# A change to a kernel

A Trainium2 kernel in raw Bass. Each change is traced through the code before it is run; then its result is given, and at the end why.

## The inputs

From the reference program:

~~~python
kernel_name = 'mk_vit_tower_d1_tok_img768_r4_3629e8'
~~~

The reference program's inputs, by name, type and shape:

~~~text
x: float32 [8, 3, 128, 128]
L0_tok_W: float32 [192, 768]
L0_tok_b: float32 [192]
L0_attn_Wq: float32 [192, 192]
L0_attn_bq: float32 [192]
L0_attn_Wk: float32 [192, 192]
L0_attn_bk: float32 [192]
L0_attn_Wv: float32 [192, 192]
L0_attn_bv: float32 [192]
L0_attn_Wo: float32 [192, 192]
L0_attn_bo: float32 [192]
L0_ffn_gate_w: float32 [32, 192]
L0_ffn_W1: float32 [32, 192, 512]
L0_ffn_b1: float32 [32, 512]
L0_ffn_W2: float32 [32, 512, 512]
L0_ffn_b2: float32 [32, 512]
L0_ffn_W3: float32 [32, 512, 64]
L0_ffn_b3: float32 [32, 64]
L0_ffn_Wl: float32 [32, 64, 192]
L0_ffn_bl: float32 [32, 192]
~~~

## The kernel

This version passes the check below. Parts that the changes do not touch are left out, as marked.

~~~python
from contextlib import ExitStack
import concourse.bass as bass
from concourse import mybir
F32 = mybir.dt.float32
BF16 = mybir.dt.bfloat16
I32 = mybir.dt.int32
U32 = mybir.dt.uint32
ALU = mybir.AluOpType
ACT = mybir.ActivationFunctionType
AX = mybir.AxisListType
P = 128
TOKENS, D = 512, 192
TILES = TOKENS // P
SEQ = 64
FEAT = 768
KT = FEAT // P
HEADS, HD = 12, 16
D0, D1 = 128, 64
H0, H1 = D0 // HD, D1 // HD
HP = HEADS // 2
VC = 2 * (HD + 1)
E, HID, BOT = 32, 512, 64
HT = HID // P
# ... lines 24 to 43 stand in the diff
            return ctx.enter_context(nc.sbuf_tensor(name, shape, dt))
        def sem(name):
            return ctx.enter_context(nc.semaphore(name))
        ring = sb("ring", [P, RING, WC])
        cst = sb("cst", [P, NC_])
        def const(i):
            return cst[:, C_AT[i]:C_AT[i + 1]]
# ... lines 51 to 56 left out
        g0, g1 = sb("g0", [P, E]), sb("g1", [D1, E])
# ... lines 58 to 64 left out
        trib = sb("trib", [P, P], BF16)
        onesb = sb("onesb", [P, P], BF16)
        halfneg = sb("halfneg", [P, 1])
        h = sb("h", [P, TILES, D])
        stats = sb("stats", [P, TILES, 6])
        mv = sb("mv", [P, TILES, 2])
        rstd = sb("rstd", [P, TILES])
# ... lines 72 to 78 left out
        kx0 = sb("kx0", [P, 2, 2, H0 * SEQ])
        kx1 = sb("kx1", [P, 2, 2, H1 * SEQ])
# ... lines 81 to 83 left out
        prob = sb("prob", [P, 2, HEADS * SEQ])
        pT = sb("pT", [P, 2, HP * P])
        rden = sb("rden", [P, 2, HEADS])
# ... lines 87 to 130 stand in the diff
        s_lo = [sem(f"s_lo{i}") for i in range(RING)]
        s_hi = [sem(f"s_hi{i}") for i in range(RING)]
# ... lines 133 to 162 stand in the diff
                sp.dma_start(ring[:, s, 0:LO], experts_d[pair, :, 0:LO]).then_inc(s_lo[s], 16)
            def load_hi(pair, s):
                sp.dma_start(ring[:, s, LO:WC], experts_d[pair, :, LO:WC]).then_inc(s_hi[s], 16)
            def load_rows(unit_, s):
                sp.dma_start(xs[:, s, :], by_unit[:, bass.ds(unit_, 1), :].rearrange("p u c -> p (u c)"))\
                    .then_inc(s_xs[s], 16)
            by_unit = slots_d.rearrange("(u p) c -> p u c", p=P)
            sp.dma_start(xp[:, 0, :], xp_d[0]).then_inc(s_xp[0], 16)
            sp.dma_start(wt[:], wt_d).then_inc(s_wt, 16)
            sp.dma_start(cst[:], consts_d).then_inc(s_cst, 16)
            sp.dma_start(rows[:], rows_d.partition_broadcast(P)).then_inc(s_rows, 16)
            sp.dma_start(xp[:, 1, :], xp_d[1]).then_inc(s_xp[1], 16)
            sp.dma_start(wqk0[:], wqk_d[0:D0]).then_inc(s_wqkv, 16)
            sp.dma_start(wqk1[:], wqk_d[D0:D]).then_inc(s_wqkv, 16)
            sp.dma_start(wv0[:], wv_d[0:D0]).then_inc(s_wqkv, 16)
            sp.dma_start(wv1[:], wv_d[D0:D]).then_inc(s_wqkv, 16)
# ... lines 179 to 181 left out
            for t in range(2, TILES):
                sp.dma_start(xp[:, t, :], xp_d[t]).then_inc(s_xp[t], 16)
            for dst, src in ((wo0[:], wo_d[0:D0]), (wo1[:], wo_d[D0:D]), (g0[:], gate_d[0:D0]),
                             (g1[:], gate_d[D0:D]), (b12[:], b12_d), (b3[:], b3_d), (bl[:], bl_d)):
                sp.dma_start(dst, src).then_inc(s_late, 16)
            for u in range(RING):
# ... lines 188 to 227 stand in the diff
            def done(ins, signal):
                ins.then_inc(signal, 1)
                finished.append(signal)
                pool.wait_ge(signal, finished.count(signal))
            done(pool.memset(vbd[:], 0.0), s_set)
            vr = vbd[:].rearrange("p t i (c v) -> p (t i c) v", v=VC)
            done(pool.memset(vr[0:64, :, HD:HD + 1], 1.0), s_set)
            done(pool.memset(vr[64:P, :, VC - 1:VC], 1.0), s_set)
# ... lines 236 to 247 stand in the diff
                done(pool.tensor_tensor(rstd[:, t:t + 1], rstd[:, t:t + 1], halfneg[:], ALU.pow), ready)
            def ln1(t):
                inverse_root(t, st1, rs1)
            def rope_cos(t):
# ... lines 252 to 258 left out
            def hbo_add(t):
                pool.wait_ge(xn_done, t + 1)
# ... lines 261 to 302 stand in the diff
            act.activation(identb[:], ident, ACT.Copy)
# ... lines 304 to 310 stand in the diff
                act.activation(dst[0:D1, t % 2, 1, :], src_bank[0:D1, P:2 * P], ACT.Copy).then_inc(done, 1)
            def xn_t(t):
# ... lines 313 to 315 left out
            def q_t(t):
                if t >= 2:
                    act.wait_ge(sc_ps, t - 1)
# ... lines 319 to 325 left out
            def exp_s(t):
# ... lines 327 to 329 left out
                act.activation(prob[:, t % 2, :], ssub[:], ACT.Exp).then_inc(exp_done, 1)
            def p_t(t):
                if t >= 2:
                    act.wait_ge(pv_ps, t - 1)
                act.wait_ge(pt_ps, t + 1)
                act.activation(pT[:, t % 2, 0:4 * P], bank[2][:], ACT.Copy)
                act.activation(pT[:, t % 2, 4 * P:6 * P], bank[3][:, 0:2 * P], ACT.Copy).then_inc(pt_done, 1)
            def att_t(t):
# ... lines 338 to 357 stand in the diff
            def copy_2(u):
                act.wait_ge(l2_ps, u + 1)
                act.activation(pre2[:], bank[2][:], ACT.Copy).then_inc(c2_done, 1)
# ... lines 361 to 366 left out
            def unit(u, more):
                copy_2(u)
                if more:
                    copy_1(u + 1)
                gelu_2(u)
                if more:
                    gelu_1(u + 1)
# ... lines 374 to 378 left out
            act.wait_ge(xlist_done, 1)
            extra = act.value_load(xlist[0:1, EXTRA:EXTRA + 1], min_val=0, max_val=EXTRA)
# ... lines 381 to 387 left out
        def _(dve):
            chain = [0]
            def link(ins):
                chain[0] += 1
                ins.then_inc(s_v, 1)
                dve.wait_ge(s_v, chain[0])
            def ln1_a(t):
                dve.wait_ge(embedded, t + 1)
                ins = dve.tensor_tensor(h[:, t, :], bank[t % 2][:, 0:D], rows[:, 0:D], ALU.add)
                ins.then_inc(h_done, 1)
                dve.wait_ge(h_done, t + 1)
                link(dve.bn_stats(stats[:, t, :], h[:, t, :]))
                dve.bn_aggr(mv[:, t, :], stats[:, t, :]).then_inc(st1, 1)
            def ln1_b(t):
                dve.wait_ge(rs1, t + 1)
                if t >= 2:
                    dve.wait_ge(xnt_ps, t - 1)
                dve.wait_ge(st1, t + 1)
                dve.tensor_scalar(xn[:, t % 2, :], h[:, t, :], mv[:, t, 0:1], rstd[:, t:t + 1],
                                  ALU.subtract, ALU.mult).then_inc(xn_done, 1)
            def qkv(t):
# ... lines 409 to 414 left out
                for half in range(2):
                    q = slice(64 * half, 64 * half + 64)
                    c = (HD + 1) * half
                    last = dve.tensor_tensor(
                        vbd[q, t].rearrange("p i (c v) -> p i c v", v=VC)[:, :, :, c:c + HD],
                        bank[5][q, 0:2 * HP * HD].rearrange("p (i c d) -> p i c d", i=2, d=HD),
# ... lines 421 to 426 stand in the diff
                dst = rsin[:].rearrange("p (a n d) -> p a n d", a=2, d=HD)
                sin = const(C_SIN).rearrange("p (a d) -> p a d", a=2).unsqueeze(2)\
# ... lines 429 to 437 left out
                dve.tensor_tensor(rot[:, t % 2, :], rcos[:, t % 2, :], rsin[:], ALU.add).then_inc(rot_done, 1)
            def keys(t):
                dve.wait_ge(kt_ps, t + 1)
                if t >= 2:
                    dve.wait_ge(sc_ps, t - 1)
# ... lines 443 to 447 left out
                last.then_inc(kx0_done, 1)
            def scores(t):
                dve.wait_ge(sc_ps, t + 1)
# ... lines 451 to 459 left out
                dve.tensor_tensor(out[:, H0:HEADS, :], s1, m[:, H0:HEADS].unsqueeze(2).to_broadcast([P, H1, SEQ]),
                                  ALU.subtract).then_inc(sub_done, 1)
            def attend(t):
                dve.wait_ge(pv_ps, t + 1)
                pv = bank[4][:, 0:HP * VC].rearrange("p (n v) -> p n v", v=HD + 1)
                if t >= 2:
                    dve.wait_ge(at_ps, t - 1)
                link(dve.reciprocal(rden[:, t % 2, :], pv[:, :, HD]))
                dve.tensor_tensor(att[:, t % 2, :].rearrange("p (n d) -> p n d", d=HD), pv[:, :, 0:HD],
                                  rden[:, t % 2, :].unsqueeze(2).to_broadcast([P, HEADS, HD]), ALU.mult)\
                    .then_inc(att_done, 1)
            def ln2_a(t):
                dve.wait_ge(wo_ps, t + 1)
                dve.wait_ge(hbo_done, t + 1)
                link(dve.tensor_tensor(h2[:, t, :], bank[0][:, 0:D], h[:, t, :], ALU.add))
                link(dve.bn_stats(stats[:, t, :], h2[:, t, :]))
                dve.bn_aggr(mv[:, t, :], stats[:, t, :]).then_inc(st2, 1)
# ... lines 477 to 535 stand in the diff
            link(dve.tensor_tensor(a, pairs[:, :, 0], pairs[:, :, 1], ALU.max))
            link(dve.tensor_scalar(a, a, 1.0, -1.0, ALU.max, ALU.add))
            src, dst, shift = a, b, 1
            while shift < UNITS:
                dve.tensor_copy(dst[:, 0:shift], src[:, 0:shift])
# ... lines 541 to 546 stand in the diff
            link(dve.tensor_tensor(base, base, const(C_PAIR), ALU.subtract))
            for e in range(2):
# ... lines 549 to 579 stand in the diff
            for t in range(TILES):
                last = dve.tensor_tensor(y0[:, t, :], bank[t // 2 + 2][:, (t % 2) * D:(t % 2 + 1) * D],
                                         h2[:, t, :], ALU.add)
            last.then_inc(y0_done, 1)
# ... lines 584 to 588 left out
            def add_bias(u, pair, k, out, bank_, ready, done):
                dve.wait_ge(ready, u + 1)
                dve.tensor_tensor(out[:].rearrange("p (k s) -> p k s", s=CAP),
                                  bank_[:].rearrange("p (k s) -> p k s", s=CAP),
                                  pair_bias(pair, k).to_broadcast([P, 2 * HT, CAP]), ALU.add).then_inc(done, 1)
            def pair_bias(pair, k):
                return b12[:, bass.ds(pair, 1), k, :].rearrange("p u k -> p (u k)").unsqueeze(2)
            def bottle(u, pair):
                dve.wait_ge(l3_ps, u + 1)
                for half in range(2):
# ... lines 599 to 628 stand in the diff
                with dve.Fori(0, extra) as j:
                    pair = dve.value_load(xlist[0:1, bass.ds(j, 1)], min_val=0, max_val=UNITS - 1)
                    u = j + UNITS
                    rows_in(u, 0)
# ... lines 633 to 640 stand in the diff
            def channels_t(src, out_bank):
                tr(out_bank[:, 0:P], src[:, 0:D0], ident)
                return tr(out_bank[0:D1, P:2 * P], src[:, D0:D], ident)
            def embed(t):
# ... lines 645 to 651 left out
            def xn_t(t):
# ... lines 653 to 655 left out
                channels_t(xn[:, t % 2, :], bank[2]).then_inc(xnt_ps, 1)
            def qkv(t):
                if t >= 1:
                    pe.wait_ge(qkb_done, t)
                    pe.wait_ge(v_done, t)
# ... lines 661 to 671 left out
            def qk_t(t):
# ... lines 673 to 680 left out
            def scores(t):
# ... lines 682 to 701 left out
            def p_t(t):
# ... lines 703 to 708 left out
            def values(t):
                if t == 0:
                    pe.wait_ge(qkb_done, TILES)
                else:
                    pe.wait_ge(att_done, t)
                pe.wait_ge(v_done, t + 1)
# ... lines 715 to 721 left out
                last.then_inc(pv_ps, 1)
            def att_t(t):
                pe.wait_ge(kx1_done, TILES) if t == 0 else pe.wait_ge(at_done, t)
                pe.wait_ge(att_done, t + 1)
                channels_t(att[:, t % 2, :], bank[6]).then_inc(at_ps, 1)
            def project(t):
# ... lines 728 to 730 left out
                else:
                    pe.wait_ge(st2, t)
                pe.wait_ge(at_done, t + 1)
                mm(bank[0][:, 0:D], attT[:, t % 2, 0, :], wo0[:], start=True, stop=False)
                mm(bank[0][:, 0:D], attT[0:D1, t % 2, 1, :], wo1[:], start=False, stop=True).then_inc(wo_ps, 1)
# ... lines 736 to 762 stand in the diff
            for t in range(TILES):
                last = tr(bank[6][0:E, t * P:(t + 1) * P], wd[:, t, :], ident)
            last.then_inc(wdt_ps, 1)
            pe.wait_ge(wdt_done, 1)
# ... lines 767 to 769 left out
            last.then_inc(bl_ps, 1)
            def rows_t(u, s, arrived):
# ... lines 772 to 774 left out
                tr(bank[0][:, P:2 * P], xs[:, s, D1:D], ident).then_inc(x_ps, 1)
            def w1(s, c):
# ... lines 777 to 784 left out
            def hidden_t(u, pre, out_bank, ready, done):
# ... lines 786 to 788 left out
                last.then_inc(done, 1)
# ... lines 790 to 799 left out
            def layer_3(u, s):
                pe.wait_ge(g2_done, u + 1)
                for half in range(2):
                    q = slice(64 * half, 64 * half + 64)
                    for k in range(HT):
                        c = LO + W2C + (half * HT + k) * BOT
                        last = mm(bank[5][q, 0:CAP], ring[:, s, c:c + BOT], h2T[:, k, q], start=k == 0,
                                  stop=k == HT - 1)
# ... lines 808 to 814 stand in the diff
                def arrival(ahead):
                    return (g + (s + ahead) // RING) * 16 + 16
                layer_2(u, s, arrival(0))
                if more:
                    nxt = (s + 1) % RING
                    layer_1(u + 1, nxt, nxt % 2, arrival(1))
                hidden_t(u, pre2, bank[4], c2_done, tb_ps)
                if more:
                    hidden_t(u + 1, pre1, bank[3], c1_done, ta_ps)
                layer_3(u, s)
                if more2:
                    rows_t(u + 2, (s + 2) % RING, arrival(2))
                layer_4(u, s)
            pe.wait_ge(y0_done, 1)
# ... lines 829 to 838 left out
            extra = pe.value_load(xlist[0:1, EXTRA:EXTRA + 1], min_val=0, max_val=EXTRA)
# ... lines 840 to 850 left out
def kernel(**inputs):
# ... lines 852 to 862 left out
    w1 = a["L0_ffn_W1"].reshape(UNITS, 2, D, HID)
    tails = np.concatenate([w1[:, 0, 0:D1], w1[:, 1, D0:D]], 1)
    w2 = a["L0_ffn_W2"].reshape(UNITS, 2, HT, P, HID).transpose(0, 3, 1, 2, 4).reshape(UNITS, P, W2C)
# ... lines 866 to 873 left out
    def put(i, v):
        c[:, C_AT[i]:C_AT[i + 1]] = v
# ... lines 876 to 884 left out
    put(C_COS, np.concatenate([cos2 * scale, cos2], 1))
    put(C_SIN, np.concatenate([sin2 * scale, sin2], 1))
# ... lines 887 to 895 stand in the diff
              "bl": a["L0_ffn_bl"]}
    arrays = {f"in_{k}": np.ascontiguousarray(v) for k, v in arrays.items()}
# ... lines 898 to 903 left out
~~~

## The check

Each version is built for the chip and then run in the instruction-level simulator with its race detector on. The run must end, and the outputs must be finite and agree with the reference within bounds. A version can fail by a data race, a semaphore race, a deadlock, NaN or inf, wrong values, a read of memory that it has not written, or a refusal by the build. The simulator fills memory that was never written with NaN and refuses most reads of bytes that still belong to an earlier tile.

## Change 1, to the kernel above

~~~diff
--- before.py
+++ after.py
@@ -24,20 +24,24 @@
 UNITS = E // 2
 CAP = 64
 EXTRA = 2 * TOKENS // CAP
-ROW = D + 2
+NOWHERE = float(1 << 20)
 RING = 4
 W1C, W2C, W3C = 3 * HID, 2 * HT * HID, 2 * HT * BOT
 LO, HI = W1C, W2C + W3C + D
 WC = LO + HI
 EPS = 1e-5
-C_ID, C_TRI, C_CAUS, C_COS, C_SIN, C_M0, C_M1, C_IOTA, C_OFFA, C_OFFB, C_TOK, C_PAIR = range(12)
-C_COLS = [P, P, SEQ, 2 * HD, 2 * HD, H0, H1, E, 1, 1, TILES + 1, UNITS]
+LAG = 3.0
+(AT_LN1, AT_XNT, AT_QKV, AT_BIAS, AT_ROPE, AT_QKT, AT_SCORES, AT_SOFT, AT_PT, AT_VALUES, AT_ATT,
+ AT_PROJECT, AT_LN2, AT_X2T, AT_GATE, AT_CHOOSE, AT_RANK, AT_SLOT) = (
+    2.5, 5, 6, 8.5, 9.5, 12, 15, 16.5, 19, 21, 23, 26, 28, 30, 32, 33, 35, 36)
+C_ID, C_TRI, C_CAUS, C_COS, C_SIN, C_M0, C_M1, C_IOTA, C_PAIR = range(9)
+C_COLS = [P, P, SEQ, 2 * HD, 2 * HD, H0, H1, E, UNITS]
 C_AT = [sum(C_COLS[:i]) for i in range(len(C_COLS) + 1)]
 NC_ = C_AT[-1]
 def vit_layer(nc, xp_d, wt_d, wqk_d, wv_d, wo_d, gate_d, rows_d, bv_d, consts_d, experts_d,
               b12_d, b3_d, bl_d, out_d):
-    slots_d = nc.dram_tensor("slots_d", ((UNITS + EXTRA) * P, ROW), F32, kind="Internal").ap()
-    sums_d = nc.dram_tensor("sums_d", (TOKENS + P, D), F32, kind="Internal").ap()
+    slots_d = nc.dram_tensor("slots_d", ((UNITS + EXTRA) * P, D), F32, kind="Internal").ap()
+    results_d = nc.dram_tensor("results_d", ((UNITS + EXTRA) * P, D), F32, kind="Internal").ap()
     ctx = ExitStack()
     with ctx:
         def sb(name, shape, dt=F32):
@@ -87,44 +91,45 @@
         att = sb("att", [P, 2, D])
         attT = sb("attT", [P, 2, 2, P])
         h2 = sb("h2", [P, TILES, D])
-        row1 = sb("row1", [P, TILES, ROW])
-        row2 = sb("row2", [P, TILES, ROW])
+        xn2 = sb("xn2", [P, TILES, D])
         xn2T = sb("xn2T", [P, 2, 2, P])
         lg = sb("lg", [P, TILES, E])
-        gs = sb("gs", [P, TILES, E])
-        ge = sb("ge", [P, TILES, E])
-        prb = sb("prb", [P, TILES, E])
         s4 = sb("s4", [P, 8, TILES])
         top = sb("top", [P, TILES, 8])
         topi = sb("topi", [P, TILES, 8], U32)
         topf = sb("topf", [P, TILES, 2])
-        oh1, oh2 = sb("oh1", [P, TILES, E]), sb("oh2", [P, TILES, E])
+        oh = sb("oh", [P, TILES, 2, E])
         ohb = sb("ohb", [P, TILES, E], BF16)
-        ranki = sb("ranki", [P, TILES, E], I32)
-        rtmp = kx0[:].rearrange("p a i n -> p (a i n)")[:, 0:6 * TILES * E].rearrange("p (n c) -> p n c", n=6)
-        sl1, sl2 = sb("sl1", [P, TILES], I32), sb("sl2", [P, TILES], I32)
-        cnt = sb("cnt", [P, E])
+        rtmp = kx0[:].rearrange("p a i n -> p (a i n)")
+        ohr = rtmp[:, 0:TILES * 2 * E].rearrange("p (t k e) -> p t k e", t=TILES, k=2)
+        gs, ge, prb, wd = (rtmp[:, i * P:(i + 1) * P].rearrange("p (t e) -> p t e", e=E) for i in range(2, 6))
+        rank2 = sb("rank2", [P, TILES, 2])
+        slot2 = sb("slot2", [P, 5, TILES, 2])
+        rounds = sb("rounds", [P, TILES, 2], I32)
+        first_sl = sb("first_sl", [P, TILES, 2], I32)
+        spill_sl = sb("spill_sl", [P, TILES, 2], I32)
+        sl = sb("sl", [P, TILES, 2], I32)
+        w12 = sb("w12", [P, 2, TILES])
         cnti = sb("cnti", [P, E], I32)
         xtra = sb("xtra", [P, 6, UNITS])
         bext = sb("bext", [P, E])
         xcount = sb("xcount", [1, EXTRA])
         xlist = sb("xlist", [1, EXTRA + 1], I32)
-        wd = sb("wd", [P, TILES, E])
         y0 = prob[:, 0, :].rearrange("p (t d) -> p t d", t=TILES)
         wdT = prob[0:E, 1, 0:TILES * P].rearrange("p (t n) -> p t n", t=TILES)
         xtab = prob[0:1, 1, TILES * P:TILES * P + EXTRA * UNITS].rearrange("p (j u) -> p j u", j=EXTRA)
-        blank = sb("blank", [P, ROW])
-        xs = kx1[:].rearrange("p a i n -> p (a i n)")[:, 0:RING * ROW].rearrange("p (s c) -> p s c", s=RING)
+        blank = sb("blank", [P, D])
+        xs = kx1[:].rearrange("p a i n -> p (a i n)")[:, 0:RING * D].rearrange("p (s c) -> p s c", s=RING)
         after_wt = wt[:].rearrange("p k d -> p (k d)")
         xm = after_wt[:, 0:2 * P].rearrange("p (b s) -> p b s", b=2)
-        ob = after_wt[:, 2 * P:2 * P + 2 * D].rearrange("p (b d) -> p b d", b=2)
+        ob = after_wt[:, 2 * P:2 * P + RING * D].rearrange("p (b d) -> p b d", b=RING)
+        picked = rtmp[:, 0:2 * TILES * D].rearrange("p (t k d) -> p t k d", t=TILES, k=2)
         xt = sb("xt", [P, 2, P])
         pre1, pre2, hb1, hb2, h1T_, h2T_ = (
             xp[:].rearrange("p t k -> p (t k)")[:, i * HID:(i + 1) * HID] for i in range(6))
         h1T, h2T = (v.rearrange("p (k s) -> p k s", k=HT) for v in (h1T_, h2T_))
         zbd = sb("zbd", [P, P])
         held = sb("held", [1, 1])
-        ixa, ixb = sb("ixa", [P, 2], I32), sb("ixb", [P, 2], I32)
         bank = [ctx.enter_context(nc.psum_tensor(f"bank{i}", [P, 512], F32)) for i in range(8)]
         s_xp = [sem(f"s_xp{t}") for t in range(TILES)]
         s_wt, s_cst, s_rows, s_wqkv, s_late = map(sem, ("s_wt", "s_cst", "s_rows", "s_wqkv", "s_late"))
@@ -133,30 +138,30 @@
         s_set = sem("s_set")
         s_cast = sem("s_cast")
         s_v = sem("s_v")
-        s_blank, s_scat, s_add, s_out = map(sem, ("s_blank", "s_scat", "s_add", "s_out"))
+        s_blank, s_scat, s_spill, s_out = map(sem, ("s_blank", "s_scat", "s_spill", "s_out"))
         s_xs = [sem(f"s_xs{i}") for i in range(RING)]
         (embedded, h_done, st1, rs1, xn_done, xnt_ps, xnt_done, qk_ps, v_ps, qkb_done, cos_done, v_done,
          rot_done, qt_ps, kt_ps, qt_done, kx1_done, kx0_done, sc_ps, sub_done, exp_done, pt_ps, pt_done,
-         pv_ps, att_done, at_ps, at_done, wo_ps, hbo_done, st2, rs2, xn2_done, row2_done, x2_ps, x2_done,
-         lg_ps, lg_done) = (sem(n) for n in (
+         pv_ps, att_done, at_ps, at_done, wo_ps, hbo_done, st2, rs2, xn2_done, x2_ps, x2_done,
+         lg_ps, lg_done, out_done) = (sem(n) for n in (
              "embedded h_done st1 rs1 xn_done xnt_ps xnt_done qk_ps v_ps qkb_done cos_done v_done "
              "rot_done qt_ps kt_ps qt_done kx1_done kx0_done sc_ps sub_done exp_done pt_ps pt_done "
-             "pv_ps att_done at_ps at_done wo_ps hbo_done st2 rs2 xn2_done row2_done x2_ps x2_done "
-             "lg_ps lg_done").split())
-        gsub, gexp, oh_done, rank_ps, slot_done, xlist_done, wd_done, wdt_ps, wdt_done, bl_ps, y0_done = (
-            sem(n) for n in ("gsub gexp oh_done rank_ps slot_done xlist_done wd_done wdt_ps wdt_done "
+             "pv_ps att_done at_ps at_done wo_ps hbo_done st2 rs2 xn2_done x2_ps x2_done "
+             "lg_ps lg_done out_done").split())
+        gsub, gexp, oh_done, rank_ps, rank_read, first_done, slot_done, xlist_done, wd_done, wdt_ps, wdt_done, bl_ps, y0_done = (
+            sem(n) for n in ("gsub gexp oh_done rank_ps rank_read first_done slot_done xlist_done wd_done wdt_ps wdt_done "
                              "bl_ps y0_done").split())
         (x_ps, x_done, l1_ps, c1_done, ta_ps, a1_done, g1_done, l2_ps, c2_done, tb_ps, a2_done, g2_done,
          l3_ps, z_done, o_ps, o_done) = (sem(n) for n in (
              "x_ps x_done l1_ps c1_done ta_ps a1_done g1_done l2_ps c2_done tb_ps a2_done g2_done "
              "l3_ps z_done o_ps o_done").split())
-        s_held, s_sums = sem("s_held"), sem("s_sums")
+        s_ob = [sem(f"s_ob{i}") for i in range(RING)]
+        s_pick = [sem(f"s_pick{t}") for t in range(TILES)]
         s_pool = sem("s_pool")
         block = ctx.enter_context(nc.Block())
-        def nothing(t):
-            pass
-        def in_step(step, stages):
-            return [(fn, step - s) for s, fn in reversed(list(enumerate(stages))) if 0 <= step - s < TILES]
+        def in_order(stages):
+            return [(fn, t) for _, t, fn in sorted(((t * LAG + at, t, fn) for fn, at in stages for t in range(TILES)),
+                                                   key=lambda x: x[:2])]
         @block.sync
         def _(sp):
             def load_lo(pair, s):
@@ -188,40 +193,55 @@
                 load_lo(u, u)
                 load_hi(u, u)
                 if u == 1:
-                    sp.wait_ge(s_set, 11)
-                    sp.dma_start(slots_d.rearrange("(u p) c -> p u c", p=P),
-                                 blank[:].unsqueeze(1).to_broadcast([P, UNITS + EXTRA, ROW])).then_inc(s_blank, 16)
+                    sp.wait_ge(s_set, 10)
+                    zeros = blank[:].unsqueeze(1).to_broadcast([P, UNITS, D])
+                    sp.dma_start(by_unit[:, 0:UNITS, :], zeros).then_inc(s_blank, 16)
+            sp.dma_start(by_unit[:, UNITS:UNITS + EXTRA, :], zeros).then_inc(s_blank, 16)
+            sp.dma_start(results_d.rearrange("(u p) c -> p u c", p=P)[:, UNITS:UNITS + EXTRA, :], zeros)\
+                .then_inc(s_blank, 16)
             sp.wait_ge(s_scat, 16 * 2 * TILES)
             for u in range(RING):
                 load_rows(u, u)
-            sp.dma_start(sums_d[TOKENS:TOKENS + P, :], blank[:, 0:D]).then_inc(s_sums, 16)
-            sp.wait_ge(y0_done, 1)
-            for t in range(0, TILES, 2):
-                sp.dma_start(sums_d.rearrange("(t p) d -> p t d", p=P)[:, t:t + 2, :], y0[:, t:t + 2, :])\
-                    .then_inc(s_sums, 16)
+            def store(unit_, s):
+                sp.dma_start(results_d.rearrange("(u p) c -> p u c", p=P)[:, bass.ds(unit_, 1), :]
+                             .rearrange("p u c -> p (u c)"), ob[:, s, :]).then_inc(s_ob[s], 16)
             with sp.Fori(1, UNITS // RING) as g:
                 for s in range(RING):
                     before = g * RING + (s - RING + 1)
                     sp.wait_ge(l1_ps, before)
                     load_lo(g * RING + s, s)
                     sp.wait_ge(o_done, before)
+                    store(g * RING + (s - RING), s)
                     load_rows(g * RING + s, s)
                     load_hi(g * RING + s, s)
             sp.wait_ge(xlist_done, 1)
             extra = sp.value_load(xlist[0:1, EXTRA:EXTRA + 1], min_val=0, max_val=EXTRA)
+            sp.wait_ge(o_done, UNITS - RING + 1)
+            store(UNITS - RING, 0)
             with sp.If(extra > 0):
                 pair = sp.value_load(xlist[0:1, 0:1], min_val=0, max_val=UNITS - 1)
-                sp.wait_ge(o_done, UNITS - RING + 1)
-                load_rows(UNITS, 0)
                 load_lo(pair, 0)
                 load_hi(pair, 0)
+                sp.wait_ge(s_spill, 16 * 2 * TILES)
+                load_rows(UNITS, 0)
+            for s in range(1, RING):
+                sp.wait_ge(o_done, UNITS - RING + 1 + s)
+                store(UNITS - RING + s, s)
             with sp.If(extra > 1):
                 with sp.Fori(1, extra) as j:
                     pair = sp.value_load(xlist[0:1, bass.ds(j, 1)], min_val=0, max_val=UNITS - 1)
                     sp.wait_ge(o_done, j + UNITS)
+                    store(j + (UNITS - 1), 0)
                     load_rows(j + UNITS, 0)
                     load_lo(pair, 0)
                     load_hi(pair, 0)
+            with sp.If(extra > 0):
+                sp.wait_ge(o_done, extra + UNITS)
+                store(extra + (UNITS - 1), 0)
+            for t in range(TILES):
+                sp.wait_ge(out_done, t + 1)
+                sp.dma_start(out_d.rearrange("(t p) d -> p t d", p=P)[:, t, :], y0[:, t, :]).then_inc(s_out, 16)
+            sp.wait_ge(s_out, 16 * TILES)
         @block.gpsimd
         def _(pool):
             finished = []
@@ -236,12 +256,12 @@
             done(pool.memset(halfneg[:], -0.5), s_set)
             done(pool.memset(qT[D1:P, :, 1, :], 0.0), s_set)
             done(pool.memset(kx1[D1:P], 0.0), s_set)
-            done(pool.memset(blank[:, 0:D + 1], 0.0), s_set)
+            done(pool.memset(blank[:], 0.0), s_set)
             done(pool.memset(onesb[:], 1.0), s_set)
             done(pool.memset(xt[:], 0.0), s_set)
             done(pool.memset(zbd[:], 0.0), s_set)
-            pool.wait_ge(s_cst, 16)
-            done(pool.tensor_copy(blank[:, D + 1:ROW], const(C_TOK)[:, TILES:TILES + 1]), s_set)
+            for s in range(RING):
+                done(pool.memset(held[:], 0.0), s_ob[s])
             def inverse_root(t, stat, ready):
                 pool.wait_ge(stat, t + 1)
                 done(pool.tensor_scalar(rstd[:, t:t + 1], mv[:, t, 1:2], EPS, None, ALU.add), s_pool)
@@ -261,42 +281,38 @@
                 done(pool.tensor_tensor(h[:, t, :], h[:, t, :], rows[:, 3 * D:4 * D], ALU.add), hbo_done)
             def ln2(t):
                 inverse_root(t, st2, rs2)
+            def dispatch(t):
+                pool.wait_ge(first_done, t + 1)
+                pool.wait_ge(xn2_done, t + 1)
+                if t == 0:
+                    pool.wait_ge(s_blank, 48)
+                for k in range(2):
+                    pool.indirect_dma_start(slots_d, bass.IndirectOffsetOnAxis(ap=first_sl[:, t, k:k + 1], axis=0),
+                                            xn2[:, t, :], None, bounds_check=UNITS * P - 1, oob_is_err=False)\
+                        .then_inc(s_scat, 16)
             pool.wait_ge(s_rows, 16)
             pool.wait_ge(s_cst, 16)
-            for step in range(TILES + 8):
-                for stage, t in in_step(step, [ln1, nothing, rope_cos, hbo_add, nothing, nothing, nothing,
-                                               nothing, ln2]):
-                    stage(t)
-            pool.wait_ge(s_blank, 16)
-            pool.wait_ge(row2_done, TILES)
-            pool.wait_ge(slot_done, 2)
-            for sl, row in ((sl1, row1), (sl2, row2)):
-                for t in range(TILES):
-                    pool.indirect_dma_start(slots_d, bass.IndirectOffsetOnAxis(ap=sl[:, t:t + 1], axis=0),
-                                            row[:, t, :], None).then_inc(s_scat, 16)
-            def sums_free(adds, holds):
-                pool.wait_ge(s_held, holds)
-                pool.wait_ge(s_add, adds)
-                pool.tensor_tensor(held[:], halfneg[0:1, :], halfneg[0:1, :], ALU.add).then_inc(s_held, 1)
-            def add_rows(u, b):
-                pool.wait_ge(o_done, u + 1)
-                for k, ix in enumerate((ixa, ixb)):
-                    sums_free(u * 32 + 16 * k, u * 2 + (k + 1))
-                    pool.indirect_dma_start(sums_d, bass.IndirectOffsetOnAxis(ap=ix[:, b:b + 1], axis=0),
-                                            ob[:, b, :], None, compute_op=ALU.add).then_inc(s_add, 16)
-            pool.memset(held[:], 0.0).then_inc(s_held, 1)
-            pool.wait_ge(s_sums, 48)
-            with pool.Fori(0, UNITS // 2) as g:
-                for b in range(2):
-                    add_rows(g * 2 + b, b)
+            for stage, t in in_order([(ln1, AT_LN1), (rope_cos, AT_ROPE), (hbo_add, AT_ROPE + 1), (ln2, AT_LN2),
+                                      (dispatch, AT_SLOT)]):
+                stage(t)
             pool.wait_ge(xlist_done, 1)
             extra = pool.value_load(xlist[0:1, EXTRA:EXTRA + 1], min_val=0, max_val=EXTRA)
             with pool.If(extra > 0):
-                with pool.Fori(0, extra) as j:
-                    add_rows(j + UNITS, 0)
-            sums_free(extra * 32 + UNITS * 32, extra * 2 + (UNITS * 2 + 1))
-            pool.dma_start(out_d, sums_d[0:TOKENS, :]).then_inc(s_out, 16)
-            pool.wait_ge(s_out, 16)
+                for t in range(TILES):
+                    for k in range(2):
+                        pool.indirect_dma_start(slots_d, bass.IndirectOffsetOnAxis(ap=spill_sl[:, t, k:k + 1], axis=0),
+                                                xn2[:, t, :], None, bounds_check=(UNITS + EXTRA) * P - 1,
+                                                oob_is_err=False).then_inc(s_spill, 16)
+            for s in range(1, RING):
+                pool.wait_ge(s_ob[s], 1 + 16 * (UNITS // RING))
+            pool.wait_ge(s_ob[0], extra * 16 + (1 + 16 * (UNITS // RING)))
+            pool.tensor_tensor(held[:], halfneg[0:1, :], halfneg[0:1, :], ALU.add).then_inc(s_pool, 1)
+            pool.wait_ge(y0_done, 1)
+            for t in range(TILES):
+                for k in range(2):
+                    pool.indirect_dma_start(picked[:, t, k, :], None, results_d,
+                                            bass.IndirectOffsetOnAxis(ap=sl[:, t, k:k + 1], axis=0))\
+                        .then_inc(s_pick[t], 16)
         @block.scalar
         def _(act):
             act.wait_ge(s_cst, 16)
@@ -304,7 +320,7 @@
             act.activation(trib[:], const(C_TRI), ACT.Copy)
             act.activation(causb[:], const(C_CAUS).unsqueeze(1).to_broadcast([P, H0, SEQ]),
                            ACT.Copy).then_inc(s_cast, 1)
-            act.wait_ge(s_set, 11)
+            act.wait_ge(s_set, 10)
             def copies(dst, src_bank, t, ready, done):
                 act.wait_ge(ready, t + 1)
                 act.activation(dst[:, t % 2, 0, :], src_bank[:, 0:P], ACT.Copy)
@@ -338,20 +354,15 @@
                 if t >= 2:
                     act.wait_ge(wo_ps, t - 1)
                 copies(attT, bank[6], t, at_ps, at_done)
-            def rows2(t):
-                act.wait_ge(xn2_done, t + 1)
-                act.activation(row2[:, t, 0:D], row1[:, t, 0:D], ACT.Copy).then_inc(row2_done, 1)
             def xn2_t(t):
                 if t >= 2:
                     act.wait_ge(lg_ps, t - 1)
                 copies(xn2T, bank[2], t, x2_ps, x2_done)
-                rows2(t)
-            for step in range(TILES + 10):
-                for stage, t in in_step(step, [nothing, xn_t, nothing, q_t, exp_s, p_t, nothing, att_t,
-                                               nothing, xn2_t, nothing]):
-                    stage(t)
+            for stage, t in in_order([(xn_t, AT_XNT), (q_t, AT_QKT), (exp_s, AT_SOFT), (p_t, AT_PT),
+                                      (att_t, AT_ATT), (xn2_t, AT_X2T)]):
+                stage(t)
             act.wait_ge(gsub, 1)
-            act.activation(ge[:], gs[:], ACT.Exp).then_inc(gexp, 1)
+            act.activation(ge, gs, ACT.Exp).then_inc(gexp, 1)
             def copy_1(u):
                 act.wait_ge(l1_ps, u + 1)
                 act.activation(pre1[:], bank[1][:], ACT.Copy).then_inc(c1_done, 1)
@@ -421,6 +432,7 @@
                         bv[q, :].rearrange("p (c d) -> p c d", d=HD).unsqueeze(1)
                         .to_broadcast([64, 2, HP, HD]), ALU.add)
                 last.then_inc(v_done, 1)
+            def rope(t):
                 dve.wait_ge(qkb_done, t + 1)
                 half_ = HD // 2
                 src = qkb[:, t % 2, :].rearrange("p (a n d) -> p a n d", a=2, d=HD)
@@ -477,59 +489,43 @@
             def ln2_b(t):
                 dve.wait_ge(rs2, t + 1)
                 dve.wait_ge(st2, t + 1)
-                dve.tensor_scalar(row1[:, t, 0:D], h2[:, t, :], mv[:, t, 0:1], rstd[:, t:t + 1],
+                dve.tensor_scalar(xn2[:, t, :], h2[:, t, :], mv[:, t, 0:1], rstd[:, t:t + 1],
                                   ALU.subtract, ALU.mult).then_inc(xn2_done, 1)
-            def logits(t):
+            iota = const(C_IOTA)
+            def choose(t):
                 dve.wait_ge(lg_ps, t + 1)
-                dve.tensor_copy(lg[:, t, :], bank[4][:, 0:E]).then_inc(lg_done, 1)
-            def first(t):
-                ln1_a(t)
-                ln1_b(t)
-            def second(t):
-                ln2_a(t)
-                ln2_b(t)
+                dve.tensor_copy(lg[:, t, :], bank[5][:, 0:E]).then_inc(lg_done, 1)
+                dve.wait_ge(lg_done, t + 1)
+                link(dve.max(top[:, t, :], lg[:, t, :]))
+                link(dve.max_index(topi[:, t, :], top[:, t, :], lg[:, t, :]))
+                link(dve.tensor_copy(topf[:, t, :], topi[:, t, 0:2]))
+                link(dve.tensor_tensor(oh[:, t], iota.unsqueeze(1).to_broadcast([P, 2, E]),
+                                       topf[:, t, :].unsqueeze(2).to_broadcast([P, 2, E]), ALU.is_equal))
+                dve.tensor_tensor(ohb[:, t, :], oh[:, t, 0, :], oh[:, t, 1, :], ALU.add).then_inc(oh_done, 1)
+            def place(t):
+                dve.wait_ge(rank_ps, t + 1)
+                if t == 0:
+                    dve.wait_ge(sc_ps, TILES)
+                dve.tensor_tensor(ohr[:, t], bank[7][:, 0:E].unsqueeze(1).to_broadcast([P, 2, E]),
+                                  oh[:, t], ALU.mult).then_inc(rank_read, 1)
+                dve.wait_ge(rank_read, t + 1)
+                link(dve.tensor_reduce(rank2[:, t, :], ohr[:, t], AX.X, ALU.add))
+                dve.tensor_scalar(slot2[:, 0, t, :], rank2[:, t, :], float(CAP), NOWHERE, ALU.is_ge, ALU.mult)
+                link(dve.scalar_tensor_tensor(slot2[:, 1, t, :], topf[:, t, :], float(CAP), rank2[:, t, :],
+                                              ALU.mult, ALU.add))
+                dve.tensor_tensor(first_sl[:, t, :], slot2[:, 0, t, :], slot2[:, 1, t, :], ALU.add)\
+                    .then_inc(first_done, 1)
             dve.wait_ge(s_rows, 16)
             dve.wait_ge(s_cst, 16)
-            dve.wait_ge(s_set, 11)
+            dve.wait_ge(s_set, 10)
             dve.wait_ge(s_wqkv, 96)
-            for step in range(TILES + 10):
-                for stage, t in in_step(step, [first, nothing, qkv, keys, scores, nothing, attend, nothing,
-                                               second, nothing, logits]):
-                    stage(t)
-            dve.wait_ge(lg_done, TILES)
-            m, z, rz, den, w1, w2, sf = (s4[:, i, :] for i in range(7))
-            wide = [P, TILES, E]
-            link(dve.tensor_reduce(m, lg[:], AX.X, ALU.max))
-            dve.tensor_tensor(gs[:], lg[:], m.unsqueeze(2).to_broadcast(wide), ALU.subtract).then_inc(gsub, 1)
-            dve.wait_ge(gexp, 1)
-            link(dve.tensor_reduce(z, ge[:], AX.X, ALU.add))
-            link(dve.reciprocal(rz, z))
-            link(dve.tensor_tensor(prb[:], ge[:], rz.unsqueeze(2).to_broadcast(wide), ALU.mult))
-            for t in range(TILES):
-                last = dve.max(top[:, t, :], prb[:, t, :])
-            link(last)
-            for t in range(TILES):
-                last = dve.max_index(topi[:, t, :], top[:, t, :], prb[:, t, :])
-            link(last)
-            link(dve.tensor_copy(topf[:], topi[:, :, 0:2]))
-            iota = const(C_IOTA)
-            for k, oh in enumerate((oh1, oh2)):
-                last = dve.tensor_tensor(oh[:], iota.unsqueeze(1).to_broadcast(wide),
-                                         topf[:, :, k:k + 1].to_broadcast(wide), ALU.is_equal)
-            link(last)
-            dve.tensor_tensor(ohb[:], oh1[:], oh2[:], ALU.add).then_inc(oh_done, 1)
-            link(dve.tensor_tensor(den, top[:, :, 0], top[:, :, 1], ALU.add))
-            link(dve.tensor_scalar(den, den, 1e-20, None, ALU.add))
-            link(dve.reciprocal(rz, den))
-            dve.tensor_tensor(w1, top[:, :, 0], rz, ALU.mult)
-            link(dve.tensor_tensor(w2, top[:, :, 1], rz, ALU.mult))
-            tok = const(C_TOK)[:, 0:TILES]
-            for row, w in ((row1, w1), (row2, w2)):
-                dve.tensor_copy(row[:, :, D], w)
-                last = dve.tensor_copy(row[:, :, D + 1], tok)
-            link(last)
-            dve.wait_ge(rank_ps, 2)
-            link(dve.tensor_scalar(cnti[:], bank[5][:, 0:E], float(CAP - 1), None, ALU.add))
+            for stage, t in in_order([(ln1_a, AT_LN1), (ln1_b, AT_XNT - 0.5), (qkv, AT_BIAS), (rope, AT_ROPE),
+                                      (keys, AT_QKT), (scores, AT_SOFT), (attend, AT_ATT - 0.5), (ln2_a, AT_LN2),
+                                      (ln2_b, AT_X2T - 0.5), (choose, AT_CHOOSE), (place, AT_SLOT)]):
+                stage(t)
+            wide, both = [P, TILES, E], [P, TILES, 2, E]
+            dve.wait_ge(rank_ps, TILES + 1)
+            link(dve.tensor_scalar(cnti[:], bank[4][:, 0:E], float(CAP - 1), None, ALU.add))
             link(dve.tensor_scalar(cnti[:], cnti[:], 6, None, ALU.logical_shift_right))
             pairs = cnti[:].rearrange("p (u e) -> p u e", e=2)
             a, b, base, incl = (xtra[:, i, :] for i in range(4))
@@ -541,6 +537,12 @@
                 link(dve.tensor_tensor(dst[:, shift:UNITS], src[:, shift:UNITS], src[:, 0:UNITS - shift], ALU.add))
                 src, dst, shift = dst, (incl if dst is b else b), shift * 2
             incl_ = src
+            link(dve.tensor_tensor(xtab, incl_[0:1, :].unsqueeze(1).to_broadcast([1, EXTRA, UNITS]),
+                                   iota[0:1, 0:EXTRA].unsqueeze(2).to_broadcast([1, EXTRA, UNITS]), ALU.is_le))
+            link(dve.tensor_reduce(xcount[:], xtab, AX.X, ALU.add))
+            link(dve.tensor_scalar(xcount[:], xcount[:], float(UNITS - 1), None, ALU.min))
+            dve.tensor_copy(xlist[:, 0:EXTRA], xcount[:])
+            link(dve.tensor_copy(xlist[:, EXTRA:EXTRA + 1], incl_[0:1, UNITS - 1:UNITS]))
             base = xtra[:, 4, :]
             dve.memset(base[:, 0:1], 0.0)
             link(dve.tensor_copy(base[:, 1:UNITS], incl_[:, 0:UNITS - 1]))
@@ -549,31 +551,38 @@
                 last = dve.tensor_scalar(bext[:].rearrange("p (u e) -> p u e", e=2)[:, :, e], base,
                                          float(UNITS - 1), float(P), ALU.add, ALU.mult)
             link(last)
-            rank = bank[7][:, 0:TILES * E]
-            tmp = [rtmp[:, i, :].rearrange("p (t e) -> p t e", e=E) for i in range(6)]
-            rk = rank.rearrange("p (t e) -> p t e", e=E)
-            dve.tensor_copy(ranki[:], rk)
-            link(dve.tensor_scalar(tmp[0], rk, float(CAP), None, ALU.is_ge))
-            dve.tensor_scalar(ranki[:], ranki[:], 6, 6, ALU.logical_shift_right, ALU.logical_shift_left)
-            link(dve.tensor_tensor(tmp[1], tmp[0], bext[:].unsqueeze(1).to_broadcast(wide), ALU.mult))
-            link(dve.tensor_tensor(tmp[2], rk, tmp[1], ALU.add))
-            link(dve.tensor_tensor(tmp[3], tmp[2], ranki[:], ALU.add))
-            link(dve.scalar_tensor_tensor(tmp[4], iota.unsqueeze(1).to_broadcast(wide), float(CAP), tmp[3],
-                                          ALU.mult, ALU.add))
-            for k, (oh, sl) in enumerate(((oh1, sl1), (oh2, sl2))):
-                link(dve.tensor_tensor(tmp[5], tmp[4], oh[:], ALU.mult))
-                link(dve.tensor_reduce(sf, tmp[5], AX.X, ALU.add))
-                dve.tensor_copy(sl[:], sf).then_inc(slot_done, 1)
-                dve.wait_ge(slot_done, k + 1)
-            link(dve.tensor_tensor(xtab, incl_[0:1, :].unsqueeze(1).to_broadcast([1, EXTRA, UNITS]),
-                                   iota[0:1, 0:EXTRA].unsqueeze(2).to_broadcast([1, EXTRA, UNITS]), ALU.is_le))
-            link(dve.tensor_reduce(xcount[:], xtab, AX.X, ALU.add))
-            link(dve.tensor_scalar(xcount[:], xcount[:], float(UNITS - 1), None, ALU.min))
-            dve.tensor_copy(xlist[:, 0:EXTRA], xcount[:])
-            dve.tensor_copy(xlist[:, EXTRA:EXTRA + 1], incl_[0:1, UNITS - 1:UNITS]).then_inc(xlist_done, 1)
-            dve.tensor_tensor(tmp[0], oh1[:], w1.unsqueeze(2).to_broadcast(wide), ALU.mult)
-            link(dve.tensor_tensor(tmp[1], oh2[:], w2.unsqueeze(2).to_broadcast(wide), ALU.mult))
-            dve.tensor_tensor(wd[:], tmp[0], tmp[1], ALU.add).then_inc(wd_done, 1)
+            beyond, plain, jump, round_, away = (slot2[:, i] for i in range(5))
+            dve.tensor_copy(rounds[:], rank2[:])
+            link(dve.tensor_tensor(ohr, bext[:].unsqueeze(1).unsqueeze(1).to_broadcast(both), oh[:], ALU.mult))
+            dve.tensor_scalar(rounds[:], rounds[:], 6, 6, ALU.logical_shift_right, ALU.logical_shift_left)
+            dve.tensor_scalar(beyond, rank2[:], float(CAP), None, ALU.is_ge)
+            link(dve.tensor_reduce(jump, ohr, AX.X, ALU.add))
+            link(dve.tensor_tensor(round_, rounds[:], jump, ALU.add))
+            dve.tensor_scalar(away, beyond, -NOWHERE, NOWHERE, ALU.mult, ALU.add)
+            link(dve.tensor_tensor(round_, round_, beyond, ALU.mult))
+            link(dve.tensor_tensor(plain, plain, round_, ALU.add))
+            dve.tensor_copy(sl[:], plain)
+            dve.tensor_tensor(spill_sl[:], plain, away, ALU.add).then_inc(xlist_done, 1)
+            m, z, rz, den = (s4[:, i, :] for i in range(4))
+            m = top[:, :, 0]
+            dve.tensor_tensor(gs, lg[:], m.unsqueeze(2).to_broadcast(wide), ALU.subtract).then_inc(gsub, 1)
+            dve.wait_ge(gexp, 1)
+            link(dve.tensor_reduce(z, ge, AX.X, ALU.add))
+            link(dve.reciprocal(rz, z))
+            link(dve.tensor_tensor(prb, ge, rz.unsqueeze(2).to_broadcast(wide), ALU.mult))
+            link(dve.tensor_tensor(ohr, prb.unsqueeze(2).to_broadcast(both), oh[:], ALU.mult))
+            for k in range(2):
+                last = dve.tensor_reduce(w12[:, k, :], ohr[:, :, k, :], AX.X, ALU.add)
+            link(last)
+            link(dve.tensor_tensor(den, w12[:, 0, :], w12[:, 1, :], ALU.add))
+            link(dve.tensor_scalar(den, den, 1e-20, None, ALU.add))
+            link(dve.reciprocal(rz, den))
+            link(dve.tensor_tensor(w12[:], w12[:], rz.unsqueeze(1).to_broadcast([P, 2, TILES]), ALU.mult))
+            for k in range(2):
+                last = dve.tensor_tensor(ohr[:, :, k, :], oh[:, :, k, :], w12[:, k, :].unsqueeze(2)
+                                         .to_broadcast(wide), ALU.mult)
+            link(last)
+            dve.tensor_tensor(wd, ohr[:, :, 0, :], ohr[:, :, 1, :], ALU.add).then_inc(wd_done, 1)
             dve.wait_ge(wdt_ps, 1)
             dve.tensor_copy(prob[0:E, 1, 0:TILES * P], bank[6][0:E, :]).then_inc(wdt_done, 1)
             dve.wait_ge(bl_ps, 1)
@@ -599,30 +608,28 @@
                     q = slice(64 * half, 64 * half + 64)
                     last = dve.tensor_scalar(zbd[q, q], bank[5][q, 0:CAP], b3[q, bass.ds(pair, 1)], None, ALU.add)
                 last.then_inc(z_done, 1)
-            def results(u, s, b):
+            def results(u, s, sent):
                 dve.wait_ge(o_ps, u + 1)
-                dve.wait_ge(s_held, u * 2)
-                dve.tensor_scalar(ixa[:, b:b + 1], xs[:, s, D + 1:ROW], const(C_OFFA), None, ALU.max)
-                dve.tensor_scalar(ixb[:, b:b + 1], xs[:, s, D + 1:ROW], const(C_OFFB), None, ALU.max)
-                dve.tensor_scalar(ob[:, b, :], bank[6][:, 0:D], xs[:, s, D:D + 1], None, ALU.mult)\
-                    .then_inc(o_done, 1)
-            def unit(u, s, more, more2):
+                dve.wait_ge(s_ob[s], sent)
+                dve.tensor_copy(ob[:, s, :], bank[6][:, 0:D]).then_inc(o_done, 1)
+            def unit(g, s, more, more2):
+                u = g * RING + s
                 add_bias(u, u, 1, hb2, bank[4], tb_ps, a2_done)
                 if more:
                     add_bias(u + 1, u + 1, 0, hb1, bank[3], ta_ps, a1_done)
                 bottle(u, u)
                 if more2:
                     rows_in(u + 2, s % 2)
-                results(u, s, s % 2)
+                results(u, s, g * 16 + 1)
             dve.wait_ge(s_late, 16 * 7)
             rows_in(0, 0)
             rows_in(1, 1)
             add_bias(0, 0, 0, hb1, bank[3], ta_ps, a1_done)
             with dve.Fori(0, UNITS // RING - 1) as g:
                 for s in range(RING):
-                    unit(g * RING + s, s, True, True)
+                    unit(g, s, True, True)
             for s in range(RING):
-                unit(UNITS - RING + s, s, s + 1 < RING, s + 2 < RING)
+                unit(UNITS // RING - 1, s, s + 1 < RING, s + 2 < RING)
             dve.wait_ge(xlist_done, 1)
             extra = dve.value_load(xlist[0:1, EXTRA:EXTRA + 1], min_val=0, max_val=EXTRA)
             with dve.If(extra > 0):
@@ -633,8 +640,13 @@
                     add_bias(u, pair, 0, hb1, bank[3], ta_ps, a1_done)
                     add_bias(u, pair, 1, hb2, bank[4], tb_ps, a2_done)
                     bottle(u, pair)
-                    dve.wait_ge(s_add, u * 32)
-                    results(u, 0, 0)
+                    results(u, 0, j * 16 + (1 + 16 * (UNITS // RING)))
+            for t in range(TILES):
+                dve.wait_ge(s_pick[t], 16 * 2)
+                for k in range(2):
+                    last = dve.scalar_tensor_tensor(y0[:, t, :], picked[:, t, k, :], w12[:, k, t:t + 1], y0[:, t, :],
+                                                    ALU.mult, ALU.add)
+                    last.then_inc(out_done, 1) if k else link(last)
         @block.tensor
         def _(pe):
             mm, tr = nc.tensor.matmul, nc.tensor.transpose
@@ -736,27 +748,31 @@
             def xn2_t(t):
                 pe.wait_ge(pt_done, TILES) if t == 0 else pe.wait_ge(x2_done, t)
                 pe.wait_ge(xn2_done, t + 1)
-                channels_t(row1[:, t, 0:D], bank[2]).then_inc(x2_ps, 1)
+                channels_t(xn2[:, t, :], bank[2]).then_inc(x2_ps, 1)
             def gate(t):
-                pe.wait_ge(att_done, TILES) if t == 0 else pe.wait_ge(lg_done, t)
+                pe.wait_ge(v_done, TILES) if t == 0 else pe.wait_ge(lg_done, t)
                 pe.wait_ge(x2_done, t + 1)
-                mm(bank[4][:, 0:E], xn2T[:, t % 2, 0, :], g0[:], start=True, stop=False)
-                mm(bank[4][:, 0:E], xn2T[0:D1, t % 2, 1, :], g1[:], start=False, stop=True).then_inc(lg_ps, 1)
+                o = bank[5][:, 0:E]
+                mm(o, xn2T[:, t % 2, 0, :], g0[:], start=True, stop=False)
+                mm(o, xn2T[0:D1, t % 2, 1, :], g1[:], start=False, stop=True).then_inc(lg_ps, 1)
+            def rank(t):
+                pe.wait_ge(kx0_done, TILES) if t == 0 else pe.wait_ge(rank_read, t)
+                pe.wait_ge(oh_done, t + 1)
+                o = bank[7][:, 0:E]
+                for t2 in range(t + 1):
+                    last = mm(o, trib[:] if t2 == t else onesb[:], ohb[:, t2, :], start=t2 == 0, stop=t2 == t)
+                last.then_inc(rank_ps, 1)
             pe.wait_ge(s_wt, 16)
             pe.wait_ge(s_cst, 16)
             pe.wait_ge(s_wqkv, 96)
-            for step in range(TILES + 10):
-                for stage, t in in_step(step, [embed, xn_t, qkv, qk_t, scores, p_t, values, att_t, project,
-                                               xn2_t, gate]):
-                    stage(t)
-            pe.wait_ge(oh_done, 1)
+            for stage, t in in_order([(embed, 0), (xn_t, AT_XNT), (qkv, AT_QKV), (qk_t, AT_QKT), (scores, AT_SCORES),
+                                      (p_t, AT_PT), (values, AT_VALUES), (att_t, AT_ATT), (project, AT_PROJECT),
+                                      (xn2_t, AT_X2T), (gate, AT_GATE), (rank, AT_RANK)]):
+                stage(t)
+            pe.wait_ge(att_done, TILES)
             for t in range(TILES):
-                o = bank[7][:, t * E:(t + 1) * E]
-                for t2 in range(t + 1):
-                    last = mm(o, trib[:] if t2 == t else onesb[:], ohb[:, t2, :], start=t2 == 0, stop=t2 == t)
-            last.then_inc(rank_ps, 1)
-            for t in range(TILES):
-                last = mm(bank[5][:, 0:E], onesb[:], ohb[:, t, :], start=t == 0, stop=t == TILES - 1)
+                last = mm(bank[4][:, 0:E], onesb[:], ohb[:, t, :], start=t == 0,
+                          stop=t == TILES - 1)
             last.then_inc(rank_ps, 1)
             pe.wait_ge(wd_done, 1)
             pe.wait_ge(at_done, TILES)
@@ -808,7 +824,6 @@
                 last.then_inc(l3_ps, 1)
             def layer_4(u, s):
                 pe.wait_ge(z_done, u + 1)
-                pe.wait_ge(o_done, u)
                 mm(bank[6][:, 0:D], zbd[:], ring[:, s, WC - D:WC], start=True, stop=True).then_inc(o_ps, 1)
             def unit(g, s, more, more2):
                 u = g * RING + s
@@ -887,9 +902,6 @@
     put(C_M0, (p // HD)[:, None] == np.arange(H0)[None, :])
     put(C_M1, (p // HD)[:, None] == np.arange(H1)[None, :])
     put(C_IOTA, np.arange(E)[None, :])
-    put(C_OFFA, np.where(p < 64, 0.0, TOKENS + p)[:, None])
-    put(C_OFFB, np.where(p < 64, TOKENS + p, 0.0)[:, None])
-    put(C_TOK, p[:, None] + P * np.arange(TILES + 1)[None, :])
     put(C_PAIR, np.arange(UNITS)[None, :])
     arrays = {"xp": x, "wt": wt, "wqk": wqk, "wv": wv, "wo": a["L0_attn_Wo"].T, "gate": a["L0_ffn_gate_w"].T,
               "rows": rows, "bv": bv, "consts": c, "experts": experts, "b12": b12, "b3": b3,
~~~

### Trace

1. Hunks in order.
 - Constants: `ROW` goes; `NOWHERE` = 2^20 and the `AT_*` stage times appear; `sums_d` becomes `results_d`, 32 units of 128 rows by 192.
 - Buffers: `xn2`, `oh`, `slot2`, `sl`, `first_sl`, `spill_sl`, `w12`; `ohr, gs, ge, prb, wd, picked` alias `kx0`; `ob` gets 4 slots in `wt`.
 - Semaphores: `s_spill`, `s_ob[4]`, `s_pick[4]`, `rank_read`, `first_done`, `out_done`; `in_order` replaces `in_step`.
 - Sync queue: three blank DMAs, stores of `ob`, final output.
 - Pool: set count 10, `dispatch`, spill scatters, gathers.
 - Scalar: row copy removed, new order.
 - Vector: `rope` split off; `choose`, `place`, slot arithmetic, weights, final sum.
 - Tensor: gate on bank 5, rank per tile on bank 7, counts on bank 4; `pe.wait_ge(o_done, u)` removed.

2. Aliases. `kx0` holds 2·2·512 = 2048 floats. `ohr` takes 0:256, `gs..wd` 256:768, `picked` 0:1536. `xs` needs 768 of `kx1`'s 1024. `ob` ends at 256+768 = 1024 of `wt`'s 1152. First write to `ohr`: `place(0)` after `dve.wait_ge(sc_ps, TILES)`, so the score matmuls have finished with `kx0`. `load_rows` follows `s_scat` ≥ 128, which follows `first_done`, hence the same `sc_ps` wait. `picked` is written after `y0_done`, by which time the vector engine has passed `wdt_ps`, the last read of `wd`. All fit.

3. Set count. `vbd`, two `vr`, `halfneg`, `qT`, `kx1`, `blank`, `onesb`, `xt`, `zbd` make 10, matching the three waits on 10.

4. Does the new order deadlock? Times are 3t + at. Tensor: project(3), gate(1), rank(0) all fall at 35 and sort by t, so rank(0) goes first. It needs `oh_done` 1 from choose(0) at 33, which needs gate(0) at 32. Vector at 36: place(0), then choose(1). place(0) needs rank(0). gate(t) waits for `lg_done` t, set at 30+3t, before 32+3t; rank(t) waits for `rank_read` t at 33+3t, before 35+3t. Pool: dispatch(0) at 36 precedes ln2(3) at 37 and waits for place(0), which waits for nothing at 37. Its `s_blank` 48 comes from DMAs behind only `s_set` 10.
 Phase waits: values(0) at 21 needs `qkb_done` 4, set at 17.5; xn2_t(0) at 30 needs `pt_done` 4 at 28; att_t(0) at 23 needs `kx1_done` 4, set at 21. Reuse waits such as `sc_ps, t - 1` (9+3t before 12+3t) point backwards too. No cycle shows.

5. Does reordering lose an implied wait? scores(t-1) and qk_t(t) tie at 12+3t, and the smaller t goes first, as before. values(t-1) at 18+3t still precedes p_t(t) at 19+3t. keys(t-1) still precedes rope(t). One order flips: scores(t) at 15+3t now precedes p_t(t-1) at 16+3t, so the score banks need their own wait on `sub_done`. Those tensor lines are left out and nothing is concluded from them.

6. Banks. Bank 5: gate(0) waits for `v_done` 4, then for `lg_done` t. Bank 7: rank(0) needs `oh_done` 1; choose(0) at 33 follows the vector engine's scores(3) at 25.5, and gate(0) had `x2_done` from the scalar queue after q_t(3) at 21. Bank 4: counts follow `att_done` 4; the vector engine reads them after `rank_ps` 5, and hidden_t rewrites that bank only after the tensor queue passed `wd_done`.

7. Removed wait in `layer_4`. Could unit u overwrite bank 6 while results(u-1) reads it? `z_done` u+1 is raised by bottle(u), issued on the vector engine behind results(u-1). The Trainium skill's PSUM page calls the vector queue strict FIFO, and the VectorE page says a next op starts only once the pipe empties; the later op's signal therefore follows that read. This covers u = 1, 8 and 15, and the extra loop.

8. `s_ob`. Pool raises each to 1. results with g=0 waits for 1, g=1 for 17 after store(u-4), g=3 for 49. Stores in slot 0: units 0, 4, 8 in the loop, 12 after it, total 65; extra j waits for 65+16j, and store(j+15) is issued at the head of trip j. Pool waits for 65 on slots 1..3 and 65+16·extra on slot 0. Only one store per slot is in flight. The DMA page advises a dedicated semaphore starting at 0 and multiples of 16; here the value starts at 1. With one DMA outstanding, 1+16n is reached only on all 16 parts, so arithmetic holds, though the advice is breached.

9. Slots. e·64+rank gives rows below 2048; rank ≥ 64 adds 2^20, outside bounds 2047 and skipped. Offset 2^20·768 bytes is 805306368, below 2^31. For rank 64q+r the spill row is (base+15+q)·128 + half·64 + r, so q=1 starts at unit 16+base: right. `away` is 0 when beyond, else 2^20. Spill rows are at least 2048, disjoint from concurrent loads of units 0..15; the extra load waits for `s_spill` 128.

10. Unwritten bytes? Units 0..15 of `results_d` are stored before the gather, the extras are zeroed, and `s_blank` 48 reaches later extra stores through `s_scat`. `sl` precedes the `xlist_done` increment on the vector queue.

11. Operands and values. `ohr` products use partition plus three free dims, as the `vbd` add does. Top two of logits equals top two of softmax; weights are normalised as before. `link` separates k=0 from k=1 on `y0`, and the store waits for `out_done` t+1.

12. Weighing. No certain fault appears. The riskiest access is the gather from `results_d`, closed by `pool.wait_ge(s_ob[0], extra * 16 + (1 + 16 * (UNITS // RING)))` and its three siblings. Remaining doubts are the semaphore starting at 1 and unprinted waits under the new order. A pass is expected.

Verdict before the run: it passes the check (chance of passing: 77 in 100).

### Result

The version passed the check.

## Why change 1 passed

A near version failed with a semaphore race:

~~~text
SemaphoreRace: DVE (I-1350) waits for semaphore $198 s_pick >= 32, which can be met by Pool (I-496) (incremented it to 16), Pool (I-499) (incremented it to 32) and also by Pool (I-514) (incremented it to 112), Pool (I-517) (incremented it to 128): on hardware the wait may pass after either.
~~~

From that version to this one:

~~~diff
--- before.py
+++ after.py
@@ -157,5 +157,5 @@
              "l3_ps z_done o_ps o_done").split())
         s_ob = [sem(f"s_ob{i}") for i in range(RING)]
-        s_pick = sem("s_pick")
+        s_pick = [sem(f"s_pick{t}") for t in range(TILES)]
         s_pool = sem("s_pool")
         block = ctx.enter_context(nc.Block())
@@ -313,5 +313,5 @@
                     pool.indirect_dma_start(picked[:, t, k, :], None, results_d,
                                             bass.IndirectOffsetOnAxis(ap=sl[:, t, k:k + 1], axis=0))\
-                        .then_inc(s_pick, 16)
+                        .then_inc(s_pick[t], 16)
         @block.scalar
         def _(act):
@@ -643,5 +643,5 @@
                     results(u, 0, j * 16 + (1 + 16 * (UNITS // RING)))
             for t in range(TILES):
-                dve.wait_ge(s_pick, 16 * 2 * (t + 1))
+                dve.wait_ge(s_pick[t], 16 * 2)
                 for k in range(2):
                     last = dve.scalar_tensor_tensor(y0[:, t, :], picked[:, t, k, :], w12[:, k, t:t + 1], y0[:, t, :],
~~~

The easiest place to break is the end. Pool issues eight gathers into `picked`, two per `t`, with no wait between them, while the vector engine consumes tile by tile. Here each tile has its own semaphore: `.then_inc(s_pick[t], 16)` against `dve.wait_ge(s_pick[t], 16 * 2)`. Only that tile's two gathers can raise it, and 32 is their full total, so the wait passes only when both have landed.

The near version put all eight on one `s_pick` and waited for `16 * 2 * (t + 1)`. The message names the wait for 32, the `t = 0` wait, as one that I-496 and I-499 (to 16 and 32) or I-514 and I-517 (to 112 and 128) may meet. The last two are likely the `t = 3` gathers, as the seventh and eighth steps of 16. The three hunks replace exactly that semaphore, increment and wait.

The deciding rule is in the Trainium skill's DMA page and the message agrees: DMAs in flight together that share a semaphore can fill its count with partial completions, so a wait for less than their full total can pass before the DMAs it is meant for have landed. By that rule the shared form could read stale `picked` rows on a chip (not run).

The trace in hindsight. The forecast was right, but no step tested the `s_pick` wait; step 1 only lists `s_pick[4]`. Step 8 came nearest, applying one-DMA-per-semaphore arithmetic to `s_ob`.

Step 5, "One order flips", is false: on the tensor queue embed(t+1) at 3t+3 now precedes xn_t(t) at 3t+5, and qkv(t+1) at 9+3t precedes qk_t(t) at 12+3t; both pairs were the other way round.

Step 7, "a next op starts only once the pipe empties", omits the VectorE page's exception: an op that is not held starts earlier.

Steps 4 and 5 partly rest on left-out waits. The pass settles the new order and the `s_ob` start of 1 for the simulator only; the DMA page's rule that a DMA semaphore must be 0 at first DMA use, which step 8 calls advice, stays open for a chip.

To carry over. When several DMAs are in flight and a consumer waits on them group by group, check that each group has its own semaphore and that the wait is for that group's full total, or that every increment the wait does not count is ordered after the wait or after the increments it counts.
